# A change to a kernel

A Trainium2 kernel in raw Bass. Each change is traced through the code before it is run; then its result is given, and at the end why.

## The inputs

The reference program's inputs, by name, type and shape:

~~~text
x: float32 [2, 256, 256]
ctx_768: float32 [2, 4096, 192]
mask_BxS_bf1: bool [2, 256]
mask_BxS2_bf1: bool [2, 4096]
L0_xattn_Wq: float32 [256, 256]
L0_xattn_bq: float32 [256]
L0_xattn_Wk: float32 [192, 256]
L0_xattn_bk: float32 [256]
L0_xattn_Wv: float32 [192, 256]
L0_xattn_bv: float32 [256]
L0_xattn_Wo: float32 [256, 256]
L0_xattn_bo: float32 [256]
L0_attn_Uq: float32 [8, 32, 32]
L0_attn_Vq: float32 [8, 32, 32]
L0_attn_bq: float32 [8, 32]
L0_attn_Uk: float32 [8, 32, 32]
L0_attn_Vk: float32 [8, 32, 32]
L0_attn_bk: float32 [8, 32]
L0_attn_Uv: float32 [8, 32, 32]
L0_attn_Vv: float32 [8, 32, 32]
L0_attn_bv: float32 [8, 32]
L0_ffn_gate_w: float32 [16, 256]
L0_ffn_w1: float32 [16, 256, 128]
L0_ffn_w3: float32 [16, 256, 128]
L0_ffn_w2: float32 [16, 128, 256]
L1_xattn_Wq: float32 [256, 128]
L1_xattn_Wk: float32 [192, 128]
L1_xattn_Wv: float32 [192, 256]
L1_xattn_W_film_in: float32 [256, 512]
L1_xattn_b_film_in: float32 [512]
L1_xattn_W_film_out: float32 [256, 512]
L1_xattn_b_film_out: float32 [512]
L1_xattn_g_norm_in: float32 [256]
L1_xattn_b_norm_in: float32 [256]
L1_xattn_g_norm_out: float32 [256]
L1_xattn_b_norm_out: float32 [256]
L1_xattn_g_ffn: float32 [256]
L1_xattn_b_ffn: float32 [256]
L1_xattn_W1: float32 [256, 1024]
L1_xattn_b1: float32 [1024]
L1_xattn_W2: float32 [1024, 256]
L1_xattn_b2: float32 [256]
L1_xattn_log_dt: float32 [256]
L1_xattn_A_re: float32 [256, 64]
L1_xattn_A_im: float32 [256, 64]
L1_xattn_C_re: float32 [256, 64]
L1_xattn_C_im: float32 [256, 64]
L1_xattn_D_skip: float32 [256]
L1_xattn_mod_gate: float32 []
L1_attn_W_Q: float32 [8, 256, 32]
L1_attn_W_K: float32 [8, 256, 32]
L1_attn_W_V: float32 [8, 256, 32]
L1_attn_W_G: float32 [256, 256]
L1_attn_W_O: float32 [256, 256]
L1_attn_gn_weight: float32 [256]
L1_attn_gn_bias: float32 [256]
L1_ffn_W: float32 [32, 256, 256]
L1_ffn_b: float32 [32, 256]
L1_ffn_ids: int32 [8]
L1_ffn_weights: float32 [8]
~~~

## The kernel

This version passes the check below. Parts that the changes do not touch are left out, as marked.

~~~python
import math
from contextlib import ExitStack
import numpy as np
import concourse.bass as bass
from concourse import mybir
F32 = mybir.dt.float32
BF16 = mybir.dt.bfloat16
I32 = mybir.dt.int32
ALU = mybir.AluOpType
ACT = mybir.ActivationFunctionType
AX = mybir.AxisListType
P = 128
D = 256
DC = 192
NB = 2
S = 256
T = NB * S
NT = T // P
S2 = 4096
H0, D0 = 16, 16
BLK = 512
NBB = S2 // BLK
NBLK = NB * NBB
NH = NB * H0
NCH = S2 // P
VW = D0 + 1
NSTK = 6
EPS = 1e-5
class Count:
    def __init__(self, nc, name, per, credit_steps=0):
        self.sem = nc.alloc_semaphore(name)
        self.per, self.credit = per, per * credit_steps + 1 if credit_steps else 0
    def give(self, eng):
        if self.credit:
            eng.sem_inc(self.sem, self.credit)
    def wait(self, eng, n, k=None):
        eng.wait_ge(self.sem, n * self.per + (self.per if k is None else k) + self.credit)
    def inc(self, ins):
        return ins.then_inc(self.sem, 1)
class Line:
    def __init__(self, nc, eng, name):
        self.eng, self.sem, self.n = eng, nc.alloc_semaphore(name), 0
        self.seen = {}
    def after(self, *tokens):
        for sem, value in tokens:
            if self.seen.get(sem.name, 0) < value:
                self.eng.wait_ge(sem, value)
                self.seen[sem.name] = value
    def done(self, ins):
        self.n += 1
        ins.then_inc(self.sem, 1)
        return (self.sem, self.n)
    def last(self):
        return (self.sem, self.n)
class Load:
    def __init__(self, nc, name):
        self.sem, self.n = nc.alloc_semaphore(name), 0
    def add(self, ins):
        self.n += 16
        ins.then_inc(self.sem, 16)
    def token(self):
        return (self.sem, self.n)
UNUSED = ()
def constants():
# ... lines 65 to 72 left out
    sign = np.tile([-1.0, 1.0], width // 2)[:, None]
# ... lines 74 to 79 left out
def build(nc, ins, out):
    pe, act, dve, pool, sp = nc.tensor, nc.scalar, nc.vector, nc.gpsimd, nc.sync
    PE, AC, DV, PO = Line(nc, pe, "pe_line"), Line(nc, act, "act_line"), Line(nc, dve, "dve_line"), Line(nc, pool, "pool_line")
    ENG = {id(x.sem.name): x for x in (PE, AC, DV, PO)}
    scopes = []
    def sb(name, shape, dt=F32):
        return scopes[-1].enter_context(nc.sbuf_tensor(name, shape, dt))
    def phase_begins():
        scopes.append(ExitStack())
    def phase_ends():
        nc.all_engine_barrier()
        scopes.pop().close()
    phase_begins()
    def load(name, pairs, eng=sp):
        ld = Load(nc, name)
        with nc.allow_non_contiguous_dma(reason="some are short vectors"):
            for dst, src in pairs:
                ld.add(eng.dma_start(dst, src))
        return ld.token()
    def row(name):
        return ins[name].rearrange("(a n) -> a n", a=1)
    bank = nc.alloc_psum_tensor("bank", [P, 8, 512], F32)
    ident = sb("ident", [P, P])
    identb = sb("identb", [P, P], BF16)
# ... lines 104 to 111 left out
    zeros = sb("zeros", [P, 512])
# ... lines 113 to 120 left out
    spare = nc.alloc_semaphore("spare")
    def hold(eng):
        eng.sem_inc(spare, 1)
    def layer_norm(dst, src, after, n_tiles=NT):
        DV.after(*after)
        for i in range(n_tiles):
            t = DV.done(dve.bn_stats(stats[:, i, :], src[:, i, :]))
        DV.after(t)
        for i in range(n_tiles):
            t = DV.done(dve.bn_aggr(mv[:, i, :], stats[:, i, :]))
        DV.after(t)
        t = DV.done(dve.tensor_scalar(rstd[:, 0:n_tiles], mv[:, 0:n_tiles, 1], EPS, None, ALU.add))
        AC.after(t)
        t = AC.done(act.sqrt(rstd[:, 0:n_tiles], rstd[:, 0:n_tiles]))
        DV.after(t)
        t = DV.done(dve.reciprocal(rstd[:, 0:n_tiles], rstd[:, 0:n_tiles]))
        DV.after(t)
        for i in range(n_tiles):
            t = DV.done(dve.tensor_scalar(dst[:, i, :], src[:, i, :], mv[:, i, 0:1], rstd[:, i:i + 1],
                                          ALU.subtract, ALU.mult))
        return t
    def features_on_partitions(dst, src, after, free, banks=(0, 1)):
        PE.after(*after, *free, t_ident)
        toks = []
        for kt in range(D // P):
            for i in range(NT):
                t = PE.done(pe.transpose(bank[:, banks[kt], i * P:(i + 1) * P], src(i, kt), ident[:, :]))
            AC.after(t, *free)
            toks.append(AC.done(act.copy(dst[:, kt, :], bank[:, banks[kt], :])))
        return toks[-1]
    NSTATE, LA, LB = 64, 32, 8
# ... lines 152 to 161 left out
    t_s4 = load("ld_s4", [(tile[:, :, :], ins["L1_xattn_" + n].rearrange("(t p) n -> p t n", p=P))
                          for tile, n in ((are, "A_re"), (aim, "A_im"), (cre, "C_re"), (cim, "C_im"))]
                + [(ldt[:, :], ins["L1_xattn_log_dt"].rearrange("(t p) -> p t", p=P))], eng=act)
    def ts(dst, src, a, b=None, op0=ALU.mult, op1=None, line=None, eng=None):
        line = line or DV
        line.after(line.last())
        return line.done(line.eng.tensor_scalar(dst, src, a, b, op0, op1) if op1 is not None
                         else line.eng.tensor_scalar(dst, src, a, b, op0))
    def tt(dst, a, b, op, line=None):
        line = line or DV
        line.after(line.last())
        return line.done(line.eng.tensor_tensor(dst, a, b, op))
    BIG = 1.5 * 2.0 ** 23
# ... lines 175 to 188 left out
    HALVINGS = 10
# ... lines 190 to 195 left out
    def cmul(outr, outi, ar, ai, br, bi, s1, s2):
        tt(s1, ar, br, ALU.mult, PO)
        tt(s2, ai, bi, ALU.mult, PO)
        tt(outr, s1, s2, ALU.subtract, PO)
        tt(s1, ar, bi, ALU.mult, PO)
        tt(s2, ai, br, ALU.mult, PO)
        return tt(outi, s1, s2, ALU.add, PO)
# ... lines 203 to 215 left out
    AR, AI = (q[:, :, :].rearrange("p t n -> p (t n)") for q in (are, aim))
    CR, CI = (q[:, :, :].rearrange("p t n -> p (t n)") for q in (cre, cim))
# ... lines 218 to 220 left out
    DV.after(t)
    t = DV.done(dve.reciprocal(wi[:, :], g1[:, :]))
    PO.after(t)
    ts(wi[:, :], wi[:, :], 2.0, 0.0, ALU.mult, ALU.add, line=PO)
# ... lines 225 to 228 left out
    cmul(AR, AI, b[0][:, :], b[1][:, :], a[0][:, :], a[1][:, :], G1, G2)
    t_z = ts(a[0][:, :], a[0][:, :], 1.0, 1.0, ALU.mult, ALU.add, line=PO)
    phase_begins()
    t_xn = layer_norm(xn, x, [t_x])
    t_xT = features_on_partitions(xT, lambda i, kt: xn[:, i, kt * P:(kt + 1) * P], [t_xn], [])
    wq = sb("wq", [P, 2, D])
    bq = sb("bq", [1, D])
    t_wq = load("ld_wq", [(wq[:, :, :], ins["L0_xattn_Wq"].rearrange("(k p) n -> p k n", p=P)),
                          (bq[:, :], row("L0_xattn_bq"))])
    qf = sb("qf", [P, T])
    qr = sb("qr", [P, T])
    qparts = sb("qparts", [P, 2, 3, T], BF16)
    q_parts_d = nc.dram_tensor("q_parts_d", [NB * D, 3, S], BF16).ap()
    k_parts_d = nc.dram_tensor("k_parts_d", [NB * D, 3, S2], BF16).ap()
    k1_parts_d = nc.dram_tensor("k1_parts_d", [NB * P, 3, S2], BF16).ap()
    def three_parts(parts, full, rest, after):
        DV.after(*after)
        t = DV.done(dve.tensor_copy(parts(0), full))
        DV.after(t)
        t = DV.done(dve.tensor_tensor(rest, full, parts(0), ALU.subtract))
        DV.after(t)
        t = DV.done(dve.tensor_copy(parts(1), rest))
        DV.after(t)
        return DV.done(dve.tensor_tensor(parts(2), rest, parts(1), ALU.subtract))
    ld_q = Load(nc, "st_qparts")
    PE.after(t_wq, t_xT, t_ones)
    for mt in range(2):
        for kt in range(2):
            pe.matmul(bank[:, 2 + mt, :], wq[:, kt, mt * P:(mt + 1) * P], xT[:, kt, :], start=(kt == 0), stop=False)
        t_q = PE.done(pe.matmul(bank[:, 2 + mt, :], bq[0:1, mt * P:(mt + 1) * P], ones[0:1, :], start=False, stop=True))
        DV.after(t_q)
        t = DV.done(dve.tensor_scalar(qf[:, :], bank[:, 2 + mt, :], float(D0) ** -0.5, None, ALU.mult))
        t = three_parts(lambda k: qparts[:, mt, k, :], qf[:, :], qr[:, :], [t])
        sp.wait_ge(*t)
        for b in range(NB):
            ld_q.add(sp.dma_start(q_parts_d[b * D + mt * P:b * D + (mt + 1) * P, :, :], qparts[:, mt, :, b * S:(b + 1) * S]))
    t_qd = ld_q.token()
    sp.wait_ge(*t_qd)
    V = sb("V", [P, NB * NCH, H0, VW])
    phase_begins()
    wkv1 = sb("wkv1", [P, 2 * D + P])
    wkv2 = sb("wkv2", [DC - P + 1, 2 * D + P])
    wk_all = [("L0_xattn_Wk", 0, D), ("L0_xattn_Wv", D, D), ("L1_xattn_Wk", 2 * D, P)]
    pairs = []
    for name, at, n in wk_all:
        pairs += [(wkv1[:, at:at + n], ins[name][0:P, :]), (wkv2[0:DC - P, at:at + n], ins[name][P:DC, :])]
    pairs += [(wkv2[DC - P:DC - P + 1, 0:D], row("L0_xattn_bk")), (wkv2[DC - P:DC - P + 1, D:2 * D], row("L0_xattn_bv"))]
    t_m = DV.done(dve.memset(wkv2[DC - P:DC - P + 1, :], 0.0))
    sp.wait_ge(*t_m)
    t_wkv = load("ld_wkv", pairs)
    cx = [sb(f"cx{j}", [P, BLK // P, DC]) for j in range(2)]
    cT1 = [sb(f"cT1_{j}", [P, BLK]) for j in range(2)]
    cT2 = [sb(f"cT2_{j}", [DC - P + 1, BLK]) for j in range(2)]
    kf = sb("kf", [P, 3, BLK])
    kr = sb("kr", [P, 3, BLK])
    kparts = [sb(f"kparts{j}", [P, 3, 3, BLK], BF16) for j in range(2)]
    for j in range(2):
        t_c = DV.done(dve.memset(cT2[j][DC - P:DC - P + 1, :], 1.0))
    t_v1 = PO.done(pool.memset(V[:, :, :, D0:VW], 1.0))
    ctx_loaded = [Count(nc, f"ctx_loaded{j}", 16) for j in range(2)]
    ctx_turned = Count(nc, "ctx_turned", 1, 1)
    cT_copied = Count(nc, "cT_copied", 2, 1)
    k_made = Count(nc, "k_made", 3)
    v_made = Count(nc, "v_made", 2, 2)
    kf_copied = Count(nc, "kf_copied", 3, 1)
    v_copied = Count(nc, "v_copied", 2, 1)
    kh_done = Count(nc, "kh_done", 6, 1)
    kl_done = Count(nc, "kl_done", 6, 1)
    kparts_out = [Count(nc, f"kparts_out{j}", 48, 1) for j in range(2)]
    for c, e in ((ctx_turned, pe), (cT_copied, act), (v_made, pe), (kf_copied, act), (v_copied, act),
                 (kh_done, dve), (kl_done, pool), (kparts_out[0], sp), (kparts_out[1], sp)):
        c.give(e)
    ctx_d = ins["ctx_768"].rearrange("b (n c p) d -> (b n) p c d", p=P, c=BLK // P)
    PE.after(t_wkv, t_c, t_q, t_xT)
    AC.after(t_v1, t_xT)
    PO.after(t_ones)
    DV.after(t_q)
    def project(batch, bpair, j):
        blk = bpair * 2 + j
        pair, n = bpair + batch * (NBB // 2), blk + batch * NBB
        ctx_turned.wait(sp, n - 1)
        sp.dma_start(cx[j][:, :, :], ctx_d[bass.ds(n, 1), :, :, :].rearrange("a p c d -> (a p) c d"))\
            .then_inc(ctx_loaded[j].sem, 16)
        ctx_loaded[j].wait(pe, pair)
        cT_copied.wait(pe, n - 1)
        for c in range(BLK // P):
            pe.transpose(bank[:, 0, c * P:(c + 1) * P], cx[j][:, c, 0:P], ident[:, :])
            ins_ = pe.transpose(bank[0:DC - P, 1, c * P:(c + 1) * P], cx[j][:, c, P:DC], ident[:, :])
        ctx_turned.inc(ins_)
        ctx_turned.wait(act, n)
        v_made.wait(act, n - 2)
        cT_copied.inc(act.copy(cT1[j][:, :], bank[:, 0, :]))
        cT_copied.inc(act.copy(cT2[j][0:DC - P, :], bank[0:DC - P, 1, :]))
        cT_copied.wait(pe, n)
        for m, at in enumerate((0, P, 2 * D)):
            kf_copied.wait(pe, n - 1, m + 1)
            pe.matmul(bank[:, 2 + m, :], wkv1[:, at:at + P], cT1[j][:, :], start=True, stop=False)
            k_made.inc(pe.matmul(bank[:, 2 + m, :], wkv2[:, at:at + P], cT2[j][:, :], start=False, stop=True))
        for c in range(BLK // P):
            if c % 2 == 0:
                v_copied.wait(pe, n - 1, c // 2 + 1)
            o = bank[:, 5 + c // 2, (c % 2) * D:(c % 2 + 1) * D]
            pe.matmul(o, cT1[j][:, c * P:(c + 1) * P], wkv1[:, D:2 * D], start=True, stop=False)
            ins_ = pe.matmul(o, cT2[j][:, c * P:(c + 1) * P], wkv2[:, D:2 * D], start=False, stop=True)
            if c % 2 == 1:
                v_made.inc(ins_)
        for m in range(3):
            k_made.wait(act, n, m + 1)
            kl_done.wait(act, n - 1, 2 * m + 1)
            kh_done.wait(act, n - 1, 2 * m + 2)
            kf_copied.inc(act.copy(kf[:, m, :], bank[:, 2 + m, :]))
            kf_copied.wait(dve, n, m + 1)
            kparts_out[j].wait(dve, pair - 1)
            kh_done.inc(dve.tensor_scalar(kparts[j][:, m, 0, :], kf[:, m, :], 1.0, None, ALU.mult))
            kh_done.wait(dve, n, 2 * m + 1)
            kl_done.wait(dve, n - 1, 2 * m + 2)
            kh_done.inc(dve.tensor_tensor(kr[:, m, :], kf[:, m, :], kparts[j][:, m, 0, :], ALU.subtract))
            kh_done.wait(pool, n, 2 * m + 2)
            kparts_out[j].wait(pool, pair - 1)
            kl_done.inc(pool.tensor_tensor(kparts[j][:, m, 1, :], kr[:, m, :], zeros[:, :], ALU.add))
            kl_done.wait(pool, n, 2 * m + 1)
            kl_done.inc(pool.tensor_tensor(kparts[j][:, m, 2, :], kr[:, m, :], kparts[j][:, m, 1, :], ALU.subtract))
            kl_done.wait(sp, n, 2 * m + 2)
            dst, row0 = (k_parts_d, batch * D + m * P) if m < 2 else (k1_parts_d, batch * P)
            sp.dma_start(dst[row0:row0 + P, :, bass.ds(blk * BLK, BLK)],
                         kparts[j][:, m, :, :]).then_inc(kparts_out[j].sem, 16)
        for h in range(2):
            v_made.wait(act, n, h + 1)
            v_copied.inc(act.copy(V[:, bass.ds(n * 4 + 2 * h, 2), :, 0:D0],
                                  bank[:, 5 + h, :].rearrange("p (c h d) -> p c h d", c=2, h=H0)))
    for batch in range(NB):
        with nc.Fori(0, NBB // 2, 1) as bpair:
            for j in range(2):
                project(batch, bpair, j)
    for j in range(2):
        kparts_out[j].wait(sp, NBLK // 2 - 1)
    phase_ends()
    PE.after(t_z, t_ident)
    for k, src in enumerate((a[0][:, :], a[1][:, :], AR, AI)):
        t = PE.done(pe.transpose(bank[:, 7, k * P:(k + 1) * P], src, ident[:, :]))
    AC.after(t)
    zz = [[sb(f"zz{k}{c}", [P, P]) for c in "ri"] for k in range(2)]
    for dst, k in ((zz[0][0][:, :], 0), (zz[0][1][:, :], 1), (Bp[0][:, :, 1, :], 0), (Bp[1][:, :, 1, :], 1),
                   (Ap[0][:, :, 0, :], 2), (Ap[1][:, :, 0, :], 3)):
        q_ = bank[:, 7, k * P:(k + 1) * P]
        t = AC.done(act.copy(dst, q_ if dst.shape[1] == P else q_.rearrange("p (q g) -> p q g", q=4)))
    s1, s2 = sb("s1", [P, 4, LA // 2, 32]), sb("s2", [P, 4, LA // 2, 32])
    PO.after(t)
    PO.done(pool.memset(Bp[0][:, :, 0, :], 1.0))
    PO.done(pool.memset(Bp[1][:, :, 0, :], 0.0))
    cur = 0
    def square(cur):
        z, y = zz[cur], zz[1 - cur]
        cmul(y[0][:, :], y[1][:, :], z[0][:, :], z[1][:, :], z[0][:, :], z[1][:, :],
             *(q[:, 0, 0:4, :].rearrange("p a g -> p (a g)") for q in (s1, s2)))
        return 1 - cur
    def extend(pw, m, cur):
        zb = [q[:, :].rearrange("p (q a g) -> p q a g", q=4, a=1).to_broadcast([P, 4, m, 32]) for q in zz[cur]]
        return cmul(pw[0][:, :, m:2 * m, :], pw[1][:, :, m:2 * m, :], pw[0][:, :, 0:m, :], pw[1][:, :, 0:m, :],
                    zb[0], zb[1], s1[:, :, 0:m, :], s2[:, :, 0:m, :])
    for m in (2, 4):
# ... lines 390 to 393 left out
        extend(Ap, m, cur)
    t_pow = ts(Bp[1][:, :, :, :], Bp[1][:, :, :, :], -1.0, 0.0, ALU.mult, ALU.add, line=PO)
    NS = NSTK * D0
    ks = [sb(f"ks{j}", [NS + 3, S2], BF16) for j in range(2)]
    qs = [sb(f"qs{j}", [NS + 3, S], BF16) for j in range(2)]
    vs = [sb(f"vs{j}", [P, NCH, VW]) for j in range(2)]
    pT = [sb(f"pT{j}", [P, 4 * S]) for j in range(2)]
    rmax = sb("rmax", [P, 2, 8])
    nmax = sb("nmax", [P, 2])
    nres = sb("nres", [P, 2])
    mparts = sb("mparts", [P, 2, 3], BF16)
    ao = sb("ao", [P, NH, 2, D0])
    rden = sb("rden", [P, 2, 2])
    for j in range(2):
        t = DV.done(dve.memset(ks[j][NS:NS + 3, :], 1.0))
    PE.after(t)
    stack_in = [Count(nc, f"stack_in{j}", 16 * 2 * NSTK) for j in range(2)]
    max_made = Count(nc, "max_made", 17)
    max_read = Count(nc, "max_read", 17, 1)
    max_step = Count(nc, "max_step", 6)
    st_made = Count(nc, "st_made", 8)
    p_made = Count(nc, "p_made", 8, 1)
    pv_made = Count(nc, "pv_made", 8, 2)
    vs_copied = Count(nc, "vs_copied", 1)
    o_done = Count(nc, "o_done", 2, 2)
    for c, e in ((max_read, dve), (p_made, act), (pv_made, pe), (o_done, dve)):
        c.give(e)
    def stack(pair, j):
        n = pair * 2 + j
        pv_made.wait(sp, n - 2)
        kd = k_parts_d[bass.ds(n * D0, D0), :, :]
        qd = q_parts_d[bass.ds(n * D0, D0), :, :]
        for s, (kp, qp) in enumerate(((0, 0), (0, 1), (0, 2), (1, 0), (1, 1), (2, 0))):
            sp.dma_start(ks[j][s * D0:(s + 1) * D0, :], kd[:, kp, :]).then_inc(stack_in[j].sem, 16)
            sp.dma_start(qs[j][s * D0:(s + 1) * D0, :], qd[:, qp, :]).then_inc(stack_in[j].sem, 16)
    def values(pair, j):
        n = pair * 2 + j
        pv_made.wait(dve, n - 2)
        vs_copied.inc(dve.tensor_scalar(vs[j][:, :, :], V[:, bass.ds((n // H0) * NCH, NCH), bass.ds(n % H0, 1), :]
                                        .rearrange("p c a d -> p c (a d)"), 1.0, None, ALU.mult))
    def max_chunk(pair, j, u):
        n, qt, c = pair * 2 + j, u // 8, u % 8
        max_read.wait(pe, n, u - 1 if u >= 2 else 0)
        max_made.inc(pe.matmul(bank[:, u % 2, :], qs[j][0:NS, qt * P:(qt + 1) * P], ks[j][0:NS, c * 512:(c + 1) * 512],
                               start=True, stop=True))
        max_made.wait(dve, n, u + 1)
        max_read.inc(dve.tensor_reduce(rmax[:, qt, c:c + 1], bank[:, u % 2, :], AX.X, ALU.max))
    def max_rows(pair, j):
        n = pair * 2 + j
        max_read.wait(dve, n, 16)
        max_step.inc(dve.tensor_reduce(nmax[:, :], rmax[:, :, :], AX.X, ALU.max, negate=True))
        for part in range(3):
            max_step.wait(dve, n, 2 * part + 1)
            max_step.inc(dve.tensor_copy(mparts[:, :, part], nmax[:, :] if part == 0 else nres[:, :]))
            if part < 2:
                max_step.wait(dve, n, 2 * part + 2)
                max_step.inc(dve.tensor_tensor(nres[:, :], nmax[:, :] if part == 0 else nres[:, :], mparts[:, :, part],
                                               ALU.subtract))
        max_step.wait(pe, n)
        max_read.wait(pe, n, 15)
        for qt in range(2):
            ins_ = pe.matmul(bank[NS:NS + 3, 0, qt * P:(qt + 1) * P], mparts[:, qt, :], identb[:, :], start=True, stop=True)
        max_made.inc(ins_)
        max_made.wait(dve, n)
        max_read.inc(dve.tensor_copy(qs[j][NS:NS + 3, :], bank[NS:NS + 3, 0, 0:S]))
    def scores(pair, j, g):
        n, b0 = pair * 2 + j, 2 + 2 * (g % 2)
        p_made.wait(pe, n if g >= 2 else n - 1, g - 1 if g >= 2 else 7 + g)
        if g == 0:
            max_read.wait(pe, n)
        for c in range(4):
            k0 = (4 * g + c) * P
            ins_ = pe.matmul(bank[:, b0 + c // 2, (c % 2) * S:(c % 2 + 1) * S], ks[j][:, k0:k0 + P], qs[j][:, :],
                             start=True, stop=True)
        st_made.inc(ins_)
        st_made.wait(act, n, g + 1)
        pv_made.wait(act, n if g >= 2 else n - 1, g - 1 if g >= 2 else 7 + g)
        p_made.inc(act.activation(pT[g % 2][:, :], bank[:, b0:b0 + 2, :].rearrange("p a k -> p (a k)"), ACT.Exp))
    def weigh(pair, j, g):
        n = pair * 2 + j
        p_made.wait(pe, n, g + 1)
        if g == 0:
            vs_copied.wait(pe, n)
            o_done.wait(pe, n - 1)
        for c in range(4):
            for qt in range(2):
                ins_ = pe.matmul(bank[:, 6 + qt, j * 32:j * 32 + VW], pT[g % 2][:, c * S + qt * P:c * S + (qt + 1) * P],
                                 vs[j][:, 4 * g + c, :], start=(g == 0 and c == 0), stop=(g == 7 and c == 3))
        pv_made.inc(ins_)
    def divide(pair, j):
        n = pair * 2 + j
        pv_made.wait(dve, n)
        o_done.inc(dve.reciprocal(rden[:, :, 0], bank[:, 6:8, j * 32 + D0]))
        o_done.wait(dve, n, 1)
        for qt in range(2):
            ins_ = dve.tensor_scalar(ao[:, bass.ds(n, 1), qt, :].rearrange("p a d -> p (a d)"),
                                     bank[:, 6 + qt, j * 32:j * 32 + D0], rden[:, qt, 0:1], None, ALU.mult)
        o_done.inc(ins_)
    def attend(pair, j, nxt):
        for g in range(8):
            scores(pair, j, g)
            if nxt:
                if g == 0:
                    stack_in[nxt[1]].wait(pe, nxt[0])
                max_chunk(*nxt, 2 * g)
                max_chunk(*nxt, 2 * g + 1)
            if g:
                weigh(pair, j, g - 1)
        weigh(pair, j, 7)
        if nxt:
            max_rows(*nxt)
        divide(pair, j)
    stack(0, 0)
    stack(0, 1)
    values(0, 0)
    values(0, 1)
    stack_in[0].wait(pe, 0)
    for u in range(16):
        max_chunk(0, 0, u)
    max_rows(0, 0)
    with nc.Fori(0, NH // 2 - 1, 1) as pair:
        attend(pair, 0, (pair, 1))
        stack(pair + 1, 0)
        values(pair + 1, 0)
        attend(pair, 1, (pair + 1, 0))
        stack(pair + 1, 1)
        values(pair + 1, 1)
    attend(NH // 2 - 1, 0, (NH // 2 - 1, 1))
    attend(NH // 2 - 1, 1, None)
    o_done.wait(pe, NH - 1)
    o_done.wait(dve, NH - 1)
    wo = sb("wo", [P, 2, D])
    bo = sb("bo", [1, D])
    t_wo = load("ld_wo", [(wo[:, :, :], ins["L0_xattn_Wo"].rearrange("(k p) n -> p k n", p=P)), (bo[:, :], row("L0_xattn_bo"))])
    aoc = sb("aoc", [P, NT, D])
    for i in range(NT):
        b, qt = i // 2, i % 2
        t = DV.done(dve.tensor_copy(aoc[:, i, :].rearrange("p (h d) -> p h d", h=H0), ao[:, b * H0:(b + 1) * H0, qt, :]))
    t_aoT = features_on_partitions(xT, lambda i, kt: aoc[:, i, kt * P:(kt + 1) * P], [t], [])
    def project_tokens(srcT, w, bias, after, first_bank=2, width=D):
        PE.after(*after)
        toks = []
        for i in range(NT):
            for kt in range(2):
                t = pe.matmul(bank[:, first_bank + i, 0:width], srcT[:, kt, i * P:(i + 1) * P], w[:, kt, :],
                              start=(kt == 0), stop=(kt == 1 and bias is None))
            if bias is not None:
                t = pe.matmul(bank[:, first_bank + i, 0:width], ones[0:1, 0:P], bias, start=False, stop=True)
            toks.append(PE.done(t))
        return toks
    def add_to_x(toks, first_bank=2):
        for i in range(NT):
            DV.after(toks[i])
            t = DV.done(dve.tensor_tensor(x[:, i, :], bank[:, first_bank + i, 0:D], x[:, i, :], ALU.add))
        return t
# ... lines 549 to 551 left out
    HA, DA = 8, 32
# ... lines 553 to 560 left out
    pairs = [(lowbv[:, :], ins["L0_attn_bv"].rearrange("h d -> (h d)").rearrange("(a n) -> a n", a=1))]
# ... lines 562 to 567 left out
        for dst, src in pairs:
# ... lines 569 to 646 left out
    NE, FI, TOP = 16, 128, 4
# ... lines 648 to 663 left out
    PAD = 4
# ... lines 665 to 717 left out
    def load_expert(pair, j):
        e = pair * 2 + j
        y_made.wait(sp, e - 2)
        for k, w in enumerate((w1_d, w3_d)):
            sp.dma_start(w13[j][:, k, :, :], w[bass.ds(e, 1), :, :].rearrange("a (k p) i -> p (a k) i", p=P)).then_inc(w_in[j].sem, 16)
        sp.dma_start(w2e[j][:, :], w2_d[bass.ds(e, 1), :, :].rearrange("a i h -> (a i) h")).then_inc(w_in[j].sem, 16)
    def expert_up(pair, j):
        e = pair * 2 + j
# ... lines 726 to 770 left out
    DCM = DC - P
# ... lines 772 to 778 left out
    KT = sb("KT", [P, 2, D])
# ... lines 780 to 793 left out
    blk = bank[:, 4:8, :].rearrange("p c n -> p (c n)").rearrange("p (g q b) -> p q b g", q=4, b=LB)
    for q in range(4):
        t = AC.done(act.copy(kst[32 * q:32 * q + 32, :, :, :].rearrange("p b t g -> p b (t g)"), blk[32 * q:32 * q + 32, q, :, :]))
    K_d = nc.dram_tensor("K_d", [S, D], F32).ap()
    sp.wait_ge(*t)
    ld = Load(nc, "st_K")
    for q in range(4):
        for t_ in range(2):
            at = t_ * P + q * 32
            ld.add(sp.dma_start(K_d.rearrange("(a b) d -> a b d", b=LB)[:, :, at:at + 32], kst[32 * q:32 * q + 32, :, t_, :]))
    sp.wait_ge(*ld.token())
    t_KT = load("ld_KT", [(KT[:, :, :], K_d.rearrange("(t p) d -> p t d", p=P))])
    wq1 = sb("wq1", [P, 2, P])
    t_w = load("ld_wq1", [(wq1[:, :, :], ins["L1_xattn_Wq"].rearrange("(k p) n -> p k n", p=P))])
    q1f, q1r, q1p = sb("q1f", [P, T]), sb("q1r", [P, T]), sb("q1p", [P, 3, T], BF16)
    q1_parts_d = nc.dram_tensor("q1_parts_d", [NB * P, 3, S], BF16).ap()
# ... lines 810 to 822 left out
    mask_d = nc.dram_tensor("mask_d", [NB, S2], BF16).ap()
    t_m = load("ld_mask", [(m8[:, :], ins["mask_BxS2_bf1"])])
# ... lines 825 to 827 left out
    ld.add(sp.dma_start(mask_d, mrow[:, :]))
    sp.wait_ge(*ld.token())
    PE.after(t_KT, t_tab)
    for c in range(2):
# ... lines 832 to 841 left out
    NM = NB * H1
# ... lines 843 to 867 left out
    GROUPS = (((0, 0), (0, 1), (1, 0)), ((0, 2), (2, 0), (1, 1)))
    def stack1(b, h):
        r = b * H1 * 2 + h * 2
        s_made.wait(sp, r - 1)
        kd = k1_parts_d[bass.ds(h * D1 + b * P, D1), :, :]
        qd = q1_parts_d[bass.ds(h * D1 + b * P, D1), :, :]
        for g in range(2):
            for s, (kp, qp) in enumerate(GROUPS[g]):
                sp.dma_start(k1s[0][g][s * D1:(s + 1) * D1, :], kd[:, kp, :]).then_inc(stack1_in.sem, 16)
                sp.dma_start(q1s[0][g][s * D1:(s + 1) * D1, :], qd[:, qp, :]).then_inc(stack1_in.sem, 16)
        sp.dma_start(k1s[0][0][NS1:NS1 + 1, :], mask_d[b:b + 1, :]).then_inc(stack1_in.sem, 16)
    def row_tile(b, h, qt):
        m = b * H1 + h
        r = m * 2 + qt
# ... lines 882 to 897 left out
        src = Sc
# ... lines 899 to 919 left out
    for b in range(NB):
        ldc = Load(nc, f"ld_cn{b}")
        ldc.add(act.dma_start(cn[:, :, :], ctxn_d[b]))
        with nc.Fori(0, H1, 1) as h:
            stack1(b, h)
            row_tile(b, h, 0)
            row_tile(b, h, 1)
        t_step.wait(pe, NM * (b + 1) - 1 if b else 2 * H1 - 1)
        t_step.wait(dve, NM * (b + 1) - 1 if b else 2 * H1 - 1)
        PE.after(ldc.token())
        prev = [None, None]
        for qt in range(2):
# ... lines 932 to 957 left out
        PE.after(DV.last())
        act.wait_ge(*DV.last())
        act.wait_ge(*PE.last())
    tm8 = sb("tm8", [P, NT], mybir.dt.uint8)
    tmask = sb("tmask", [P, NT])
# ... lines 963 to 982 left out
    NAMES = ("g_norm_in", "b_norm_in", "g_norm_out", "b_norm_out", "g_ffn", "b_ffn", "D_skip")
    pairs = [(wv1[:, :], ins["L1_xattn_Wv"][0:P, :]), (wv2[:, :], ins["L1_xattn_Wv"][P:DC, :]),
             (mgate[:, :], ins["L1_xattn_mod_gate"].rearrange("(a n) -> a n", a=1).to_broadcast([P, 1]))]
# ... lines 986 to 989 left out
    HID = 4 * D
    MT = HID // P
# ... lines 992 to 999 left out
    VEC = {n: vecs[:, k, :] for k, n in enumerate(NAMES)}
    def seq(*fns):
        for fn in fns:
            DV.after(DV.last())
            t = DV.done(fn())
        return t
# ... lines 1006 to 1014 left out
    for k in range(2):
        toks = []
        PE.after(t_ct)
        for i in range(NT):
# ... lines 1019 to 1024 left out
            t_mod = AC.done(act.activation(mod[:, k, i, :], bank[:, 4 + i, :], ACT.Copy, scale=mgate[:, 0:1]))
    def affine(dst, src, g, b, i):
        seq(lambda: dve.tensor_tensor(dst[:, i, :], src[:, i, :], VEC[g], ALU.mult),
            lambda: dve.tensor_tensor(dst[:, i, :], dst[:, i, :], VEC[b], ALU.add))
    def modulate(dst, k, i):
        seq(lambda: dve.scalar_tensor_tensor(dst[:, i, :], mod[:, k, i, 0:D], 1.0, dst[:, i, :], ALU.add, ALU.mult),
            lambda: dve.tensor_tensor(dst[:, i, :], dst[:, i, :], mod[:, k, i, D:2 * D], ALU.add))
# ... lines 1032 to 1103 left out
    HR, DR = 8, 32
# ... lines 1105 to 1113 left out
    pairs = [(wr_[c][:, k, :].rearrange("p (h e) -> p h e", h=HR), ins["L1_attn_W_" + c][:, k * P:(k + 1) * P, :].rearrange("h p e -> p h e"))
             for c in "QKV" for k in range(2)]
# ... lines 1116 to 1186 left out
        for qt in range(2):
# ... lines 1188 to 1214 left out
    KA = 8
# ... lines 1216 to 1247 left out
    done = Load(nc, "stored")
    done.add(sp.dma_start(out.rearrange("b (t p) d -> p (b t) d", p=P), x[:, :, :]))
    sp.wait_ge(*done.token())
def kernel(**inputs):
    import numpy as _np
# ... lines 1253 to 1256 left out
    for name in inputs:
# ... lines 1258 to 1265 left out
        aps[name] = nc.dram_tensor("in_" + name, a.shape, mybir.dt.from_np(a.dtype), kind="ExternalInput").ap()
    for name, a in constants().items():
        arrays["in_" + name] = a
        aps[name] = nc.dram_tensor("in_" + name, a.shape, mybir.dt.from_np(a.dtype), kind="ExternalInput").ap()
    out = nc.dram_tensor("out_x", (NB, S, D), F32, kind="ExternalOutput").ap()
# ... lines 1271 to 1274 left out
~~~

## The check

Each version is built for the chip and then run in the instruction-level simulator with its race detector on. The run must end, and the outputs must be finite and agree with the reference within bounds. A version can fail by a data race, a semaphore race, a deadlock, NaN or inf, wrong values, a read of memory that it has not written, or a refusal by the build. The simulator fills memory that was never written with NaN and refuses most reads of bytes that still belong to an earlier tile.

## Change 1, to the kernel above

~~~diff
--- before.py
+++ after.py
@@ -25,6 +25,7 @@
 NCH = S2 // P
 VW = D0 + 1
 NSTK = 6
+STACK = ((0, 0), (0, 1), (0, 2), (1, 0), (1, 1), (2, 0))
 EPS = 1e-5
 class Count:
     def __init__(self, nc, name, per, credit_steps=0):
@@ -229,6 +230,29 @@
     cmul(AR, AI, b[0][:, :], b[1][:, :], a[0][:, :], a[1][:, :], G1, G2)
     t_z = ts(a[0][:, :], a[0][:, :], 1.0, 1.0, ALU.mult, ALU.add, line=PO)
     phase_begins()
+    V = sb("V", [P, NB * NCH, H0, VW])
+    phase_begins()
+    wkv1 = sb("wkv1", [P, 2 * D + P])
+    wkv2 = sb("wkv2", [DC - P + 1, 2 * D + P])
+    wk_all = [("L0_xattn_Wk", 0, D), ("L0_xattn_Wv", D, D), ("L1_xattn_Wk", 2 * D, P)]
+    pairs = []
+    for name, at, n in wk_all:
+        pairs += [(wkv1[:, at:at + n], ins[name][0:P, :]), (wkv2[0:DC - P, at:at + n], ins[name][P:DC, :])]
+    pairs += [(wkv2[DC - P:DC - P + 1, 0:D], row("L0_xattn_bk")), (wkv2[DC - P:DC - P + 1, D:2 * D], row("L0_xattn_bv"))]
+    t_m = DV.done(dve.memset(wkv2[DC - P:DC - P + 1, :], 0.0))
+    act.wait_ge(*t_m)
+    t_wkv = load("ld_wkv", pairs, eng=act)
+    cx = [sb(f"cx{j}", [P, BLK // P, DC]) for j in range(2)]
+    ctx_d = ins["ctx_768"].rearrange("b (n c p) d -> (b n) p c d", p=P, c=BLK // P)
+    ctx_loaded = [Count(nc, f"ctx_loaded{j}", 16) for j in range(2)]
+    ctx_turned = Count(nc, "ctx_turned", 1, 2)
+    ctx_turned.give(pe)
+    def load_ctx(n, j):
+        ctx_turned.wait(sp, n - 2)
+        sp.dma_start(cx[j][:, :, :], ctx_d[bass.ds(n, 1), :, :, :].rearrange("a p c d -> (a p) c d"))\
+            .then_inc(ctx_loaded[j].sem, 16)
+    for j in range(2):
+        load_ctx(j, j)
     t_xn = layer_norm(xn, x, [t_x])
     t_xT = features_on_partitions(xT, lambda i, kt: xn[:, i, kt * P:(kt + 1) * P], [t_xn], [])
     wq = sb("wq", [P, 2, D])
@@ -238,7 +262,7 @@
     qf = sb("qf", [P, T])
     qr = sb("qr", [P, T])
     qparts = sb("qparts", [P, 2, 3, T], BF16)
-    q_parts_d = nc.dram_tensor("q_parts_d", [NB * D, 3, S], BF16).ap()
+    q_stack_d = nc.dram_tensor("q_stack_d", [NH, NSTK, D0, S], BF16).ap()
     k_parts_d = nc.dram_tensor("k_parts_d", [NB * D, 3, S2], BF16).ap()
     k1_parts_d = nc.dram_tensor("k1_parts_d", [NB * P, 3, S2], BF16).ap()
     def three_parts(parts, full, rest, after):
@@ -259,24 +283,11 @@
         DV.after(t_q)
         t = DV.done(dve.tensor_scalar(qf[:, :], bank[:, 2 + mt, :], float(D0) ** -0.5, None, ALU.mult))
         t = three_parts(lambda k: qparts[:, mt, k, :], qf[:, :], qr[:, :], [t])
-        sp.wait_ge(*t)
+        act.wait_ge(*t)
         for b in range(NB):
-            ld_q.add(sp.dma_start(q_parts_d[b * D + mt * P:b * D + (mt + 1) * P, :, :], qparts[:, mt, :, b * S:(b + 1) * S]))
-    t_qd = ld_q.token()
-    sp.wait_ge(*t_qd)
-    V = sb("V", [P, NB * NCH, H0, VW])
-    phase_begins()
-    wkv1 = sb("wkv1", [P, 2 * D + P])
-    wkv2 = sb("wkv2", [DC - P + 1, 2 * D + P])
-    wk_all = [("L0_xattn_Wk", 0, D), ("L0_xattn_Wv", D, D), ("L1_xattn_Wk", 2 * D, P)]
-    pairs = []
-    for name, at, n in wk_all:
-        pairs += [(wkv1[:, at:at + n], ins[name][0:P, :]), (wkv2[0:DC - P, at:at + n], ins[name][P:DC, :])]
-    pairs += [(wkv2[DC - P:DC - P + 1, 0:D], row("L0_xattn_bk")), (wkv2[DC - P:DC - P + 1, D:2 * D], row("L0_xattn_bv"))]
-    t_m = DV.done(dve.memset(wkv2[DC - P:DC - P + 1, :], 0.0))
-    sp.wait_ge(*t_m)
-    t_wkv = load("ld_wkv", pairs)
-    cx = [sb(f"cx{j}", [P, BLK // P, DC]) for j in range(2)]
+            h0 = b * H0 + mt * (P // D0)
+            for s, (kp, qp) in enumerate(STACK):
+                ld_q.add(act.dma_start(q_stack_d[h0:h0 + P // D0, s, :, :], qparts[:, mt, qp, b * S:(b + 1) * S]))
     cT1 = [sb(f"cT1_{j}", [P, BLK]) for j in range(2)]
     cT2 = [sb(f"cT2_{j}", [DC - P + 1, BLK]) for j in range(2)]
     kf = sb("kf", [P, 3, BLK])
@@ -285,8 +296,6 @@
     for j in range(2):
         t_c = DV.done(dve.memset(cT2[j][DC - P:DC - P + 1, :], 1.0))
     t_v1 = PO.done(pool.memset(V[:, :, :, D0:VW], 1.0))
-    ctx_loaded = [Count(nc, f"ctx_loaded{j}", 16) for j in range(2)]
-    ctx_turned = Count(nc, "ctx_turned", 1, 1)
     cT_copied = Count(nc, "cT_copied", 2, 1)
     k_made = Count(nc, "k_made", 3)
     v_made = Count(nc, "v_made", 2, 2)
@@ -295,20 +304,15 @@
     kh_done = Count(nc, "kh_done", 6, 1)
     kl_done = Count(nc, "kl_done", 6, 1)
     kparts_out = [Count(nc, f"kparts_out{j}", 48, 1) for j in range(2)]
-    for c, e in ((ctx_turned, pe), (cT_copied, act), (v_made, pe), (kf_copied, act), (v_copied, act),
+    for c, e in ((cT_copied, act), (v_made, pe), (kf_copied, act), (v_copied, act),
                  (kh_done, dve), (kl_done, pool), (kparts_out[0], sp), (kparts_out[1], sp)):
         c.give(e)
-    ctx_d = ins["ctx_768"].rearrange("b (n c p) d -> (b n) p c d", p=P, c=BLK // P)
     PE.after(t_wkv, t_c, t_q, t_xT)
     AC.after(t_v1, t_xT)
     PO.after(t_ones)
     DV.after(t_q)
-    def project(batch, bpair, j):
-        blk = bpair * 2 + j
-        pair, n = bpair + batch * (NBB // 2), blk + batch * NBB
-        ctx_turned.wait(sp, n - 1)
-        sp.dma_start(cx[j][:, :, :], ctx_d[bass.ds(n, 1), :, :, :].rearrange("a p c d -> (a p) c d"))\
-            .then_inc(ctx_loaded[j].sem, 16)
+    def turn(batch, bpair, j):
+        pair, n = bpair + batch * (NBB // 2), bpair * 2 + j + batch * NBB
         ctx_loaded[j].wait(pe, pair)
         cT_copied.wait(pe, n - 1)
         for c in range(BLK // P):
@@ -319,6 +323,9 @@
         v_made.wait(act, n - 2)
         cT_copied.inc(act.copy(cT1[j][:, :], bank[:, 0, :]))
         cT_copied.inc(act.copy(cT2[j][0:DC - P, :], bank[0:DC - P, 1, :]))
+    def project(batch, bpair, j):
+        blk = bpair * 2 + j
+        pair, n = bpair + batch * (NBB // 2), blk + batch * NBB
         cT_copied.wait(pe, n)
         for m, at in enumerate((0, P, 2 * D)):
             kf_copied.wait(pe, n - 1, m + 1)
@@ -357,11 +364,25 @@
             v_copied.inc(act.copy(V[:, bass.ds(n * 4 + 2 * h, 2), :, 0:D0],
                                   bank[:, 5 + h, :].rearrange("p (c h d) -> p c h d", c=2, h=H0)))
     for batch in range(NB):
-        with nc.Fori(0, NBB // 2, 1) as bpair:
-            for j in range(2):
-                project(batch, bpair, j)
+        n0 = batch * NBB
+        turn(batch, 0, 0)
+        with nc.Fori(0, NBB // 2 - 1, 1) as bpair:
+            load_ctx(bpair * 2 + 2 + n0, 0)
+            turn(batch, bpair, 1)
+            project(batch, bpair, 0)
+            load_ctx(bpair * 2 + 3 + n0, 1)
+            turn(batch, bpair + 1, 0)
+            project(batch, bpair, 1)
+        if batch < NB - 1:
+            load_ctx(n0 + NBB, 0)
+        turn(batch, NBB // 2 - 1, 1)
+        project(batch, NBB // 2 - 1, 0)
+        if batch < NB - 1:
+            load_ctx(n0 + NBB + 1, 1)
+        project(batch, NBB // 2 - 1, 1)
     for j in range(2):
         kparts_out[j].wait(sp, NBLK // 2 - 1)
+    sp.wait_ge(*ld_q.token())
     phase_ends()
     PE.after(t_z, t_ident)
     for k, src in enumerate((a[0][:, :], a[1][:, :], AR, AI)):
@@ -372,6 +393,7 @@
                    (Ap[0][:, :, 0, :], 2), (Ap[1][:, :, 0, :], 3)):
         q_ = bank[:, 7, k * P:(k + 1) * P]
         t = AC.done(act.copy(dst, q_ if dst.shape[1] == P else q_.rearrange("p (q g) -> p q g", q=4)))
+    PE.after(t)
     s1, s2 = sb("s1", [P, 4, LA // 2, 32]), sb("s2", [P, 4, LA // 2, 32])
     PO.after(t)
     PO.done(pool.memset(Bp[0][:, :, 0, :], 1.0))
@@ -394,138 +416,217 @@
         extend(Ap, m, cur)
     t_pow = ts(Bp[1][:, :, :, :], Bp[1][:, :, :, :], -1.0, 0.0, ALU.mult, ALU.add, line=PO)
     NS = NSTK * D0
-    ks = [sb(f"ks{j}", [NS + 3, S2], BF16) for j in range(2)]
-    qs = [sb(f"qs{j}", [NS + 3, S], BF16) for j in range(2)]
-    vs = [sb(f"vs{j}", [P, NCH, VW]) for j in range(2)]
+    HK = S2 // 2
+    ks = [sb(f"ks{i}", [NS + 3, S2], BF16) for i in range(4)]
+    qs = [sb(f"qs{j}", [NS + 3, S], BF16) for j in range(4)]
+    vs = [sb(f"vs{j}", [P, NCH, 32]) for j in range(2)]
     pT = [sb(f"pT{j}", [P, 4 * S]) for j in range(2)]
-    rmax = sb("rmax", [P, 2, 8])
+    rmax = [sb(f"rmax{j}", [P, 2, 8]) for j in range(2)]
     nmax = sb("nmax", [P, 2])
     nres = sb("nres", [P, 2])
     mparts = sb("mparts", [P, 2, 3], BF16)
     ao = sb("ao", [P, NH, 2, D0])
-    rden = sb("rden", [P, 2, 2])
+    oT = sb("oT", [P, S])
+    fold = sb("fold", [P, VW])
+    rden = sb("rden", [P, 2])
+    for i in range(4):
+        t = DV.done(dve.memset(ks[i][NS:NS + 3, :], 1.0))
     for j in range(2):
-        t = DV.done(dve.memset(ks[j][NS:NS + 3, :], 1.0))
-    PE.after(t)
-    stack_in = [Count(nc, f"stack_in{j}", 16 * 2 * NSTK) for j in range(2)]
-    max_made = Count(nc, "max_made", 17)
-    max_read = Count(nc, "max_read", 17, 1)
+        t_vz = DV.done(dve.memset(vs[j][:, :, :], 0.0))
+    PO.after(t_vz)
+    t_f = DV.done(dve.tensor_copy(fold[0:32, :], ident[0:32, 0:VW]))
+    for q in range(1, 4):
+        t_f = DV.done(dve.tensor_copy(fold[32 * q:32 * q + 32, :], ident[0:32, 0:VW]))
+    PE.after(t_f)
+    key_in = [Count(nc, f"key_in{i}", 16 * NSTK) for i in range(4)]
+    query_in = [Count(nc, f"query_in{j}", 16) for j in range(4)]
+    max_made = Count(nc, "max_made", 16)
+    max_read = Count(nc, "max_read", 16, 1)
+    rows_made = Count(nc, "rows_made", 1)
+    rows_read = Count(nc, "rows_read", 1, 1)
     max_step = Count(nc, "max_step", 6)
-    st_made = Count(nc, "st_made", 8)
+    st_made = Count(nc, "st_made", 8, 4)
     p_made = Count(nc, "p_made", 8, 1)
-    pv_made = Count(nc, "pv_made", 8, 2)
+    pv_made = Count(nc, "pv_made", 8, 4)
     vs_copied = Count(nc, "vs_copied", 1)
+    oT_copied = Count(nc, "oT_copied", 1, 1)
+    o_made = Count(nc, "o_made", 1, 1)
     o_done = Count(nc, "o_done", 2, 2)
-    for c, e in ((max_read, dve), (p_made, act), (pv_made, pe), (o_done, dve)):
+    for c, e in ((max_read, dve), (rows_read, act), (st_made, pe), (p_made, act), (pv_made, pe), (oT_copied, act), (o_made, pe), (o_done, dve)):
         c.give(e)
-    def stack(pair, j):
-        n = pair * 2 + j
-        pv_made.wait(sp, n - 2)
+    def load_queries(four, i):
+        n = four * 4 + i
+        st_made.wait(sp, n - 4)
+        sp.dma_start(qs[i][0:NS, :], q_stack_d[bass.ds(n, 1), :, :, :].rearrange("a s d q -> (a s d) q"))\
+            .then_inc(query_in[i].sem, 16)
+    def load_keys(four, i):
+        n = four * 4 + i
+        st_made.wait(sp, n - 4)
         kd = k_parts_d[bass.ds(n * D0, D0), :, :]
-        qd = q_parts_d[bass.ds(n * D0, D0), :, :]
-        for s, (kp, qp) in enumerate(((0, 0), (0, 1), (0, 2), (1, 0), (1, 1), (2, 0))):
-            sp.dma_start(ks[j][s * D0:(s + 1) * D0, :], kd[:, kp, :]).then_inc(stack_in[j].sem, 16)
-            sp.dma_start(qs[j][s * D0:(s + 1) * D0, :], qd[:, qp, :]).then_inc(stack_in[j].sem, 16)
-    def values(pair, j):
-        n = pair * 2 + j
-        pv_made.wait(dve, n - 2)
-        vs_copied.inc(dve.tensor_scalar(vs[j][:, :, :], V[:, bass.ds((n // H0) * NCH, NCH), bass.ds(n % H0, 1), :]
-                                        .rearrange("p c a d -> p c (a d)"), 1.0, None, ALU.mult))
-    def max_chunk(pair, j, u):
-        n, qt, c = pair * 2 + j, u // 8, u % 8
-        max_read.wait(pe, n, u - 1 if u >= 2 else 0)
-        max_made.inc(pe.matmul(bank[:, u % 2, :], qs[j][0:NS, qt * P:(qt + 1) * P], ks[j][0:NS, c * 512:(c + 1) * 512],
+        for s, (kp, qp) in enumerate(STACK):
+            sp.dma_start(ks[i][s * D0:(s + 1) * D0, :], kd[:, kp, :]).then_inc(key_in[i].sem, 16)
+    def values(four, i):
+        n, j = four * 4 + i, i % 2
+        pv_made.wait(pool, n - 2)
+        hold(pool)
+        vs_copied.inc(pool.tensor_tensor(vs[j][:, :, 0:VW], V[:, bass.ds((n // H0) * NCH, NCH), bass.ds(n % H0, 1), :]
+                                         .rearrange("p c a d -> p c (a d)"),
+                                         zeros[:, 0:VW].rearrange("p (a d) -> p a d", a=1).to_broadcast([P, NCH, VW]), ALU.add))
+    def max_chunk(four, i, u):
+        n, qt, c, b = four * 4 + i, u // 8, u % 8, u % 2
+        if u == 0:
+            query_in[i].wait(pe, four)
+            key_in[i].wait(pe, four)
+        if u < 2:
+            max_read.wait(pe, n - 1, u + 15)
+        else:
+            max_read.wait(pe, n, u - 1)
+        max_made.inc(pe.matmul(bank[:, b, :], qs[i][0:NS, qt * P:(qt + 1) * P], ks[i][0:NS, c * 512:(c + 1) * 512],
                                start=True, stop=True))
         max_made.wait(dve, n, u + 1)
-        max_read.inc(dve.tensor_reduce(rmax[:, qt, c:c + 1], bank[:, u % 2, :], AX.X, ALU.max))
-    def max_rows(pair, j):
-        n = pair * 2 + j
-        max_read.wait(dve, n, 16)
-        max_step.inc(dve.tensor_reduce(nmax[:, :], rmax[:, :, :], AX.X, ALU.max, negate=True))
-        for part in range(3):
-            max_step.wait(dve, n, 2 * part + 1)
-            max_step.inc(dve.tensor_copy(mparts[:, :, part], nmax[:, :] if part == 0 else nres[:, :]))
-            if part < 2:
-                max_step.wait(dve, n, 2 * part + 2)
-                max_step.inc(dve.tensor_tensor(nres[:, :], nmax[:, :] if part == 0 else nres[:, :], mparts[:, :, part],
-                                               ALU.subtract))
+        max_read.inc(dve.tensor_reduce(rmax[i % 2][:, qt, c:c + 1], bank[:, b, :], AX.X, ALU.max))
+    def max_rows_step(four, i, k):
+        n, part = four * 4 + i, (k - 1) // 2
+        if k == 0:
+            max_read.wait(dve, n, 16)
+            max_step.inc(dve.tensor_reduce(nmax[:, :], rmax[i % 2][:, :, :], AX.X, ALU.max, negate=True))
+            return
+        max_step.wait(dve, n, k)
+        src = nmax if part == 0 else nres
+        if k % 2:
+            max_step.inc(dve.tensor_copy(mparts[:, :, part], src[:, :]))
+        else:
+            max_step.inc(dve.tensor_tensor(nres[:, :], src[:, :], mparts[:, :, part], ALU.subtract))
+    def max_rows(four, i):
+        n = four * 4 + i
         max_step.wait(pe, n)
-        max_read.wait(pe, n, 15)
+        o_done.wait(pe, n - 2)
         for qt in range(2):
-            ins_ = pe.matmul(bank[NS:NS + 3, 0, qt * P:(qt + 1) * P], mparts[:, qt, :], identb[:, :], start=True, stop=True)
-        max_made.inc(ins_)
-        max_made.wait(dve, n)
-        max_read.inc(dve.tensor_copy(qs[j][NS:NS + 3, :], bank[NS:NS + 3, 0, 0:S]))
-    def scores(pair, j, g):
-        n, b0 = pair * 2 + j, 2 + 2 * (g % 2)
+            ins_ = pe.matmul(bank[NS:NS + 3, 7, qt * P:(qt + 1) * P], mparts[:, qt, :], identb[:, :],
+                             start=True, stop=True)
+        rows_made.inc(ins_)
+        rows_made.wait(act, n)
+        rows_read.inc(act.copy(qs[i][NS:NS + 3, :], bank[NS:NS + 3, 7, 0:S]))
+    def scores(four, i, g):
+        n, j, b0 = four * 4 + i, i % 2, 2 + 2 * (g % 2)
         p_made.wait(pe, n if g >= 2 else n - 1, g - 1 if g >= 2 else 7 + g)
         if g == 0:
-            max_read.wait(pe, n)
+            rows_read.wait(pe, n)
         for c in range(4):
             k0 = (4 * g + c) * P
-            ins_ = pe.matmul(bank[:, b0 + c // 2, (c % 2) * S:(c % 2 + 1) * S], ks[j][:, k0:k0 + P], qs[j][:, :],
+            ins_ = pe.matmul(bank[:, b0 + c // 2, (c % 2) * S:(c % 2 + 1) * S], ks[i][:, k0:k0 + P], qs[i][:, :],
                              start=True, stop=True)
         st_made.inc(ins_)
         st_made.wait(act, n, g + 1)
         pv_made.wait(act, n if g >= 2 else n - 1, g - 1 if g >= 2 else 7 + g)
         p_made.inc(act.activation(pT[g % 2][:, :], bank[:, b0:b0 + 2, :].rearrange("p a k -> p (a k)"), ACT.Exp))
-    def weigh(pair, j, g):
-        n = pair * 2 + j
+    def weigh(four, i, g):
+        n, j = four * 4 + i, i % 2
         p_made.wait(pe, n, g + 1)
         if g == 0:
             vs_copied.wait(pe, n)
-            o_done.wait(pe, n - 1)
+            oT_copied.wait(pe, n - 1)
         for c in range(4):
-            for qt in range(2):
-                ins_ = pe.matmul(bank[:, 6 + qt, j * 32:j * 32 + VW], pT[g % 2][:, c * S + qt * P:c * S + (qt + 1) * P],
-                                 vs[j][:, 4 * g + c, :], start=(g == 0 and c == 0), stop=(g == 7 and c == 3))
+            ins_ = pe.matmul(bank[32 * c:32 * c + 32, 6, 0:S], vs[j][:, 4 * g + c, :], pT[g % 2][:, c * S:(c + 1) * S],
+                             start=(g == 0), stop=(g == 7))
         pv_made.inc(ins_)
-    def divide(pair, j):
-        n = pair * 2 + j
-        pv_made.wait(dve, n)
-        o_done.inc(dve.reciprocal(rden[:, :, 0], bank[:, 6:8, j * 32 + D0]))
+    def sum_out(four, i):
+        n = four * 4 + i
+        pv_made.wait(act, n)
+        o_made.wait(act, n - 1)
+        oT_copied.inc(act.copy(oT[:, :], bank[:, 6, 0:S]))
+    def add_quarters(four, i):
+        n = four * 4 + i
+        oT_copied.wait(pe, n)
+        o_done.wait(pe, n - 1)
+        for qt in range(2):
+            ins_ = pe.matmul(bank[:, 7, qt * 32:qt * 32 + VW], oT[:, qt * P:(qt + 1) * P], fold[:, :], start=True, stop=True)
+        o_made.inc(ins_)
+    def divide(four, i):
+        n = four * 4 + i
+        o_made.wait(dve, n)
+        o_done.inc(dve.reciprocal(rden[:, :], bank[:, 7, 0:64].rearrange("p (a k) -> p a k", a=2)[:, :, D0]))
         o_done.wait(dve, n, 1)
         for qt in range(2):
             ins_ = dve.tensor_scalar(ao[:, bass.ds(n, 1), qt, :].rearrange("p a d -> p (a d)"),
-                                     bank[:, 6 + qt, j * 32:j * 32 + D0], rden[:, qt, 0:1], None, ALU.mult)
+                                     bank[:, 7, qt * 32:qt * 32 + D0], rden[:, qt:qt + 1], None, ALU.mult)
         o_done.inc(ins_)
-    def attend(pair, j, nxt):
+    LEAD = 2
+    def attend(four, i, before, nxt, after_nxt):
         for g in range(8):
-            scores(pair, j, g)
-            if nxt:
-                if g == 0:
-                    stack_in[nxt[1]].wait(pe, nxt[0])
-                max_chunk(*nxt, 2 * g)
-                max_chunk(*nxt, 2 * g + 1)
+            slots = []
+            for u in (2 * g, 2 * g + 1):
+                m = nxt if u + 2 * LEAD < 16 else after_nxt
+                slots.append((*m, (u + 2 * LEAD) % 16) if m else None)
+            if g == 8 - LEAD and nxt:
+                max_rows_step(*nxt, 0)
+            if slots[0]:
+                max_chunk(*slots[0])
+            if g == 7 and nxt:
+                max_rows(*nxt)
+            if g == 8 - LEAD and nxt:
+                max_rows_step(*nxt, 1)
+                max_rows_step(*nxt, 2)
+            scores(four, i, g)
+            if g == 1 and before:
+                add_quarters(*before)
+            if slots[1]:
+                max_chunk(*slots[1])
+            if g == 8 - LEAD and nxt:
+                max_rows_step(*nxt, 3)
+                max_rows_step(*nxt, 4)
+                max_rows_step(*nxt, 5)
+            if g == 0 and before:
+                weigh(*before, 7)
+                sum_out(*before)
+            if g == 1 and before:
+                divide(*before)
+            if g == 1 and nxt:
+                values(*nxt)
             if g:
-                weigh(pair, j, g - 1)
-        weigh(pair, j, 7)
-        if nxt:
-            max_rows(*nxt)
-        divide(pair, j)
-    stack(0, 0)
-    stack(0, 1)
-    values(0, 0)
-    values(0, 1)
-    stack_in[0].wait(pe, 0)
+                weigh(four, i, g - 1)
+    for i in range(4):
+        load_queries(0, i)
+        load_keys(0, i)
+        if i < 1:
+            values(0, i)
     for u in range(16):
         max_chunk(0, 0, u)
+    for k in range(6):
+        max_rows_step(0, 0, k)
     max_rows(0, 0)
-    with nc.Fori(0, NH // 2 - 1, 1) as pair:
-        attend(pair, 0, (pair, 1))
-        stack(pair + 1, 0)
-        values(pair + 1, 0)
-        attend(pair, 1, (pair + 1, 0))
-        stack(pair + 1, 1)
-        values(pair + 1, 1)
-    attend(NH // 2 - 1, 0, (NH // 2 - 1, 1))
-    attend(NH // 2 - 1, 1, None)
+    for u in range(2 * LEAD):
+        max_chunk(0, 1, u)
+    def place(four, i):
+        return (four + i // 4, i % 4)
+    def steps_of(four, first=False):
+        for i in range(4):
+            last = four == NH // 4 - 1 if isinstance(four, int) else False
+            attend(four, i, place(four, i - 1) if not (first and i == 0) else None,
+                   place(four, i + 1) if not (last and i > 2) else None,
+                   place(four, i + 2) if not (last and i > 1) else None)
+            if not last and i:
+                load_queries(four + 1, i - 1)
+                load_keys(four + 1, i - 1)
+    steps_of(0, first=True)
+    with nc.Fori(1, NH // 4 - 1, 1) as four:
+        load_queries(four, 3)
+        load_keys(four, 3)
+        steps_of(four)
+    four = NH // 4 - 1
+    load_queries(four, 3)
+    load_keys(four, 3)
+    steps_of(four)
+    weigh(four, 3, 7)
+    sum_out(four, 3)
+    add_quarters(four, 3)
+    divide(four, 3)
     o_done.wait(pe, NH - 1)
     o_done.wait(dve, NH - 1)
     wo = sb("wo", [P, 2, D])
     bo = sb("bo", [1, D])
     t_wo = load("ld_wo", [(wo[:, :, :], ins["L0_xattn_Wo"].rearrange("(k p) n -> p k n", p=P)), (bo[:, :], row("L0_xattn_bo"))])
-    aoc = sb("aoc", [P, NT, D])
+    aoc = pT[0][:, :].rearrange("p (t d) -> p t d", t=NT)
     for i in range(NT):
         b, qt = i // 2, i % 2
         t = DV.done(dve.tensor_copy(aoc[:, i, :].rearrange("p (h d) -> p h d", h=H0), ao[:, b * H0:(b + 1) * H0, qt, :]))
~~~

### Trace

1. Diff, hunk by hunk.
- `STACK` names the six part pairs.
- `V`, `wkv1/2` and `cx` move ahead of the layer norm; the `wkv` load moves to the act queue; `ctx_turned` gets credit 2; `load_ctx` is split out.
- `q_parts_d` becomes `q_stack_d [32,6,16,256]`, stored from act, with 24 DMAs on `ld_q`.
- `project` splits into `turn` and `project`, pipelined one block ahead. The `ld_q` wait moves to the phase end.
- `PE.after(t)` is added after the copies out of bank 7.
- Attention: four `ks`/`qs`, `vs` padded to 32 columns, two `rmax`, new `oT` and `fold`, `values` on pool, bank 6 for weighted sums, bank 7 for rows and quarter sums, new counters, loop over fours.
- `aoc` becomes a view of `pT[0]`.

2. `load_ctx`. The credit is 1*2+1 = 3, and the wait is (n-2)+1+3 = n+2. For n=0 and 1 this asks 2 and 3, which the credit meets. For n=2 it asks 4, meaning `turn` 0 has finished with `cx[0]`. Batch 0 loads 0, 1, then 2..7 in three trips, then 8 and 9 after turns 6 and 7. Batch 1 loads 10..15. `ctx_loaded[j].wait(pe, pair)` asks 16*pair+16, and each load precedes its turn on sp without needing a later turn. No cycle.

3. Does `turn(n+1)` before `project(n)` overwrite live data? PE waits `cT_copied` for block n before rewriting banks 0/1. ACT waits `v_made.wait(act, n - 2)`, which for block n+1 means all matmuls of n-1, the previous user of `cT1[j]`. Those were issued earlier on PE, and the Trainium skill (tensor engine page) states that matmuls complete in program order. Closed.

4. Removed waits: sp used to wait for the q stores before loading `wkv`, which ordered PE behind the DVE reads of banks 2/3. Can `project(0)` now write bank 2 under `dve.tensor_scalar(qf[:, :], bank[:, 2 + mt, :]`? `PE.after(t_wkv, t_c, ...)` remains. `t_c` is taken from memsets placed after the q loop, and its line count needs every earlier DVE increment, including both reads of `qf`. Ordered. `qparts` lives until `phase_ends`, and `sp.wait_ge(*ld_q.token())` before that barrier covers both its reuse and the reads of `q_stack_d`.

5. The store's destination is `[8,16,256]` and its source `[128,256]`. Element order agrees: partition = head*16+d, so row (h, s, d) receives the right data. Whether the builder demands equal ranks is not shown. Read back as `(a s d) q`, it gives 96 rows in the order that `load_keys` uses.

6. Queries and keys. `st_made` credit is 33; the wait (n-4)*8+8+33 = 8n+9. n=3 asks 33, met; n=4 asks 41, all scores of head 0. NH=32, so fours run 0, 1..6, 7. `steps_of(four)` loads (four+1, 0..2) after heads 1..3, and (four,3) at the next start, so all heads through 31 load once. `attend(four,1)` first needs (four,3) at g=6, already issued. `key_in` has 6 DMAs = 96 per turn, and the next batch is issued only after the earlier scores. Closed.

7. Max chunks. Before the loop: head 0 u=0..15, head 1 u=0..3. `attend` g=0 gives u=4,5, g=5 gives 14,15, g=6,7 give the following head's 0..3. For u<2 the wait is 16n+u+16, which with credit 17 means the chunk two earlier has been read. n=0 asks 16 and 17; n=31, u=0 asks 512, consistent. Steps 0..5 at g=6 read `rmax[(i+1)%2]` while new chunks write the other. `max_step` increments six times, each step waiting for k. PE's read of `mparts` precedes later chunks whose `max_made` DVE awaits before rewriting it.

8. Bank 7. Rows of head n wait `o_done.wait(pe, n - 2)`: 2n+3, so n=1 asks 5 = credit and n=2 asks 7 after divide 0. ACT's read is closed by `rows_read.wait(pe, n)` in `scores` g=0, before `add_quarters` at g=1. DVE's reads are closed by `o_done`. First use follows the new `PE.after(t)`. No two engines meet there.

9. Bank 6. Each c writes partitions 32c..32c+31, its own quadrant, and `start=(g == 0)` clears only that quadrant, per the Trainium skill's PSUM page, so four interleaved groups are independent. Output is 32x256; lhsT `[128,32]`, rhs `[128,256]`. `oT_copied.wait(pe, n-1)` protects the next start. Row 17..31 weights are zeroed: `t_vz` precedes the pool copy. `fold` is identity on p%32, so the sum over four quarters gives 17 columns with the denominator at 16. `ident` was awaited by PE before the barrier that DVE passed.

10. Could the delayed `weigh(before,7)` deadlock? `scores(h,0)` asks `p_made(h-1,7)`; its exp asks `pv_made(h-1,7)`, issued in the previous attend. PE then issues weigh 7; ACT copies `oT` after exp 0; PE's `add_quarters` at g=1 follows. exp(h,1) asks weigh 7, issued. For h=0 the asks are 8, 8, 32, 33, within credits 9 and 33. The ACT order exp 0, `oT` copy, exp 1 matches PE's.

11. `values` on pool reads SBUF only, and waits `pv_made` of n-2 before rewriting `vs[j]`; weigh 7 of that head was issued at g=0, `values` at g=1. Head 1 is filled in attend(0,0). `weigh` waits `vs_copied`.

12. End: attend(7,3) has no next; the four trailing calls finish head 31, whose `o_done` DVE awaits before writing `aoc` into `pT[0]`; its PE readers precede `o_made`. View: 4*256 = 1024 columns, exact.

13. Space. Attention adds 16384 (`ks`), 1024 (`qs`), 3840 (`vs`), 1024 (`oT`), about 130 small, and gives back 4096 (`aoc`) and 13312 (`wq`..`qparts` now end earlier): near +5 KB. Outer tiles such as `Ap` are left out, so the total cannot be formed.

14. Weighing: no ordering or value fault found. The riskiest access is the shared bank 7, closed by `rows_read` and `o_done`. What remains is a refusal over space or the unequal DMA shapes, neither shown. The forecast is a pass.

Verdict before the run: it passes the check (chance of passing: 77 in 100).

### Result

The version passed the check.

## Why change 1 passed

A near version failed with a data race:

~~~text
PsumBankConflict: PSUM bank conflict (core 0): PE WRITE(bank) and the earlier Activation READ(bank) both use PSUM bank 7, partitions 96-127, and nothing orders them: the earlier instruction is Activation instruction #158 and engine PE is only synchronized with Activation instructions through #152.
Prior Instruction I-1953 : ACT TensorCopy out=[dt.float32@Api_set:[[4096, 128], [1024, 4], [1, 32]]] in=[dt.float32@bank_set+3968:[[4096, 128], [1, 128]]]  update:S[act_line]++1
[cut]
~~~

From that version to this one:

~~~diff
--- before.py
+++ after.py
@@ -394,4 +394,5 @@
         q_ = bank[:, 7, k * P:(k + 1) * P]
         t = AC.done(act.copy(dst, q_ if dst.shape[1] == P else q_.rearrange("p (q g) -> p q g", q=4)))
+    PE.after(t)
     s1, s2 = sb("s1", [P, 4, LA // 2, 32]), sb("s2", [P, 4, LA // 2, 32])
     PO.after(t)
~~~

The easiest break was the first attention write to bank 7. Before attention, six ACT copies read bank 7 on their way to `zz`, `Bp` and `Ap`. Change 1 makes `max_rows` the next PE writer: `bank[NS:NS + 3, 7, qt * P:(qt + 1) * P]`, with `NS` 96.

For head 0, `max_rows` waits `max_step.wait(pe, n)`, which only DVE increments, and `o_done.wait(pe, n - 2)`, which asks 3 of a credit of 5. The max chunks' loads come from sp and their reads from DVE. None of these makes PE wait for the six copies.

The near version lacked only `PE.after(t)`. Its message has PE synchronized with ACT through #152 while the reader is #158, a gap of six. The reader's offset 3968 is 7*512 + 384, the k = 3 copy into `Ap[1]`. The printed part of the message shows no PE instruction, so `max_rows` is the likely writer; partitions 96-127 are the quadrant holding rows 96 to 98.

In the kernel before the change `max_rows` used bank 0. Bank 7 was first written by `weigh`, after `p_made.wait(pe, n, g + 1)` on an ACT exp issued behind those copies.

The rule, from the message: two engines' accesses to one bank and the same partitions need an order. `t` is the last copy's token, and `PE.after(t)` supplies it.

On a chip. No chip run of this version is shown, and a pass in the simulator leaves that open.

The trace in hindsight. Step 8 decided it: "First use follows the new `PE.after(t)`" names the line whose absence failed in the near version. It did not show that no other wait covers the copies.

Step 10 has one false number: "the asks are 8, 8, 32, 33". For h=0 the `p_made` asks are 8 and 9, since -8 + 7 + g + 9 = 8 + g; the credit of 9 still meets both.

Three wordings are also wrong, without effect on the verdict. Step 1's "credit 2" is the `credit_steps` argument; the credit is 3, as step 2 has it. Step 4's "both reads of `qf`" are the two DVE reads of banks 2 and 3 that write `qf`. Step 7 says that steps 0..5 read `rmax` and that each waits for k; only step 0 reads `rmax`, after `max_read.wait(dve, n, 16)`, and steps 1 to 5 work on `nmax`, `nres` and `mparts`.

The other counts hold on recount, including the space change: 4988 bytes net with `fold`, `rden` and `rmax`. The pass settles step 5's doubt about unequal DMA shapes and step 13's doubt about space, which rested on left-out allocations.

To carry over. When a change gives a PSUM bank a new first writer, list the last readers from the earlier stage and check that the new writer's engine waits for them, since the old writer's ordering may have come from a wait the new one lacks.
